# A change to a kernel

A Trainium2 kernel in raw Bass for eight cores. Each change is traced through the code before it is run; then its result is given, and at the end why.

## The inputs

The reference program's inputs, by name, type and shape, before any split over the cores:

~~~text
L0_attn_hidden_states: float32 [2, 4096, 2048]
L0_attn_Wq: float32 [2048, 2048]
L0_attn_Wk: float32 [2048, 512]
L0_attn_Wv: float32 [2048, 512]
L0_attn_Wo: float32 [2048, 2048]
L0_ffn_gate_w: int32 [8192, 2048]
L0_ffn_gate_scale: float32 [8192]
L0_ffn_up_w: int32 [8192, 2048]
L0_ffn_up_scale: float32 [8192]
L0_ffn_down_w: int32 [2048, 8192]
L0_ffn_down_scale: float32 [2048]
~~~

## The kernel

This version passes the check below. Parts that the changes do not touch are left out, as marked.

~~~python
import contextlib
import numpy as np
import ml_dtypes
import concourse.bass as bass
import concourse.mybir as mybir
from concourse.bass_utils import run_bass_kernel_spmd
F32 = mybir.dt.float32
BF16 = mybir.dt.bfloat16
F16 = mybir.dt.float16
I32 = mybir.dt.int32
U16 = mybir.dt.uint16
AF = mybir.ActivationFunctionType
ALU = mybir.AluOpType
AX = mybir.AxisListType
B, S, D = 2, 4096, 2048
HQ, HKV, HD = 16, 4, 128
NCORES = 8
T = 1024
HALO = 512
TK = T + HALO
KC = D // 128
IC = 8192 // 128
NQT = T // 128
EPS = 1e-5
BIG = 1.0e30
HALF = 32
NP = IC // 2
HP = NP // 2
FIN = 12
NIT = HQ * NQT
NPR = 8
LAG = 13
PLAG = 11
NQU = 28
SB0 = 16512
KB = 1024
def build_nc():
    nc = bass.Bass("TRN2", target_bir_lowering=False)
    x_own = nc.dram_tensor("x_own", [KC, 128, T], F32, kind="ExternalInput")
    x_halo = nc.dram_tensor("x_halo", [128, KC * HALO], F32, kind="ExternalInput")
    x_res = nc.dram_tensor("x_res", [NQT, 128, D], F32, kind="ExternalInput")
    masks = nc.dram_tensor("masks", [128, 512], BF16, kind="ExternalInput")
    later = nc.dram_tensor("later", [128, 128], U16, kind="ExternalInput")
    parts = nc.dram_tensor("parts", [128, 1024], BF16, kind="ExternalInput")
    wq_os = nc.dram_tensor("wq_os", [HQ, 128, 2048], F32, kind="ExternalInput")
    wk_os = nc.dram_tensor("wk_os", [HKV, 128, 2048], F32, kind="ExternalInput")
    wv_ks = nc.dram_tensor("wv_ks", [KC, 128, 512], F32, kind="ExternalInput")
    wo_bs = nc.dram_tensor("wo_bs", [4, 128, HQ * 512], F32, kind="ExternalInput")
    wg_is = nc.dram_tensor("wg_is", [IC, 128, 2048], I32, kind="ExternalInput")
    wu_is = nc.dram_tensor("wu_is", [IC, 128, 2048], I32, kind="ExternalInput")
    wd_bs = nc.dram_tensor("wd_bs", [4, 16, 128, 2048], I32, kind="ExternalInput")
    gu_scl = nc.dram_tensor("gu_scl", [128, 128], F32, kind="ExternalInput")
    d_scl = nc.dram_tensor("d_scl", [128, D], F32, kind="ExternalInput")
    ident = nc.dram_tensor("ident", [128, 128], BF16, kind="ExternalInput")
    y1s = nc.dram_tensor("y1s", [NQT, 128, D], F32)
    y_out = nc.dram_tensor("y", [NQT, 128, D], F32, kind="ExternalOutput")
    def at(name, cols, dt, off):
        return nc.alloc_sbuf_tensor_at(name, [128, cols], dt, offset=SB0 + off)
# ... lines 59 to 63 left out
    kT = at("kT", HKV * TK, BF16, 92 * KB)
# ... lines 65 to 67 left out
    msk = at("msk", 512, BF16, 136 * KB)
    prt = at("prt", 1024, BF16, 137 * KB)
    ltr = at("ltr", 128, U16, 139 * KB)
    prb_off = [136 * KB + 6400 + 1280 * i for i in range(6)] + [192 * KB + 512 + 5120 + 1280 * i for i in range(2)]
    prb = [at(f"prb{i}", 512, BF16, prb_off[i]) for i in range(NPR)]
    pT_off = [150 * KB, 155 * KB, 192 * KB + 512]
    pT = [at(f"pT{i}", 5 * 512, BF16, pT_off[i]) for i in range(3)]
    attn = at("attn", HQ * T, BF16, 160 * KB)
# ... lines 76 to 98 left out
    idn = at("idn", 128, BF16, o + 8704)
    mins = [at(f"mins{i}", 1, F32, o + 8960 + 32 * i) for i in range(8)]
# ... lines 101 to 114 left out
    def hcols(c, a, n):
        return ht[c // 4][:, T * (c % 4) + a:T * (c % 4) + a + n]
    with contextlib.ExitStack() as ctx:
        ps = [ctx.enter_context(nc.psum_tensor(f"ps{i}", [128, 1024], F32)) for i in range(4)]
        def bank(b):
            return ps[b // 2][:, 512 * (b % 2):512 * (b % 2) + 512]
        def sem(name):
            return ctx.enter_context(nc.semaphore(name))
# ... lines 123 to 132 left out
        ld_wd = [sem(f"ld_wd{i}") for i in range(4)]
        st_sp = [sem(f"st_sp{i}") for i in range(2)]
        ld_yb = sem("ld_yb")
        st_yb = [sem(f"st_yb{i}") for i in range(2)]
        ld_sy = [sem(f"ld_sy{i}") for i in range(4)]
        ld_wf = [sem(f"ld_wf{i}") for i in range(2)]
        st_y = sem("st_y")
        pe_p, pe_sc, pe_pv, pe_q = sem("pe_p"), sem("pe_sc"), sem("pe_pv"), sem("pe_q")
        pe_wo, pe_m, pe_wd, pe_dt, pe_f = (sem("pe_wo"), sem("pe_m"), sem("pe_wd"), sem("pe_dt"), sem("pe_f"))
        ve_p, ve_min, ve_rec, ve_pv = sem("ve_p"), sem("ve_min"), sem("ve_rec"), sem("ve_pv")
        ve_fold, ve_part = sem("ve_fold"), sem("ve_part")
        po_nm = sem("po_nm")
        ld_pt = [sem(f"ld_pt{i}") for i in range(8)]
        ve_wo, ve_bn, ve_ag, ve_eps, ve_rs, ve_nm, ve_y7 = (sem("ve_wo"), sem("ve_bn"), sem("ve_ag"), sem("ve_eps"),
                                                            sem("ve_rs"), sem("ve_nm"), sem("ve_y7"))
        ve_t3, ve_t2, ve_t4, ve_t1, ve_cw, ve_s = (sem("ve_t3"), sem("ve_t2"), sem("ve_t4"), sem("ve_t1"),
                                                   sem("ve_cw"), sem("ve_s"))
        ve_b, ve_u2, ve_u3, ve_c21, ve_u4, ve_c22, ve_c12 = (sem("ve_b"), sem("ve_u2"), sem("ve_u3"), sem("ve_c21"),
                                                             sem("ve_u4"), sem("ve_c22"), sem("ve_c12"))
        ve_h, ve_cd, ve_dx, ve_da, ve_cf = sem("ve_h"), sem("ve_cd"), sem("ve_dx"), sem("ve_da"), sem("ve_cf")
        ac_p, ac_exp, ac_q, ac_sd, ac_y1, ac_cw, ac_a, ac_sil, ac_yn = (
            sem("ac_p"), sem("ac_exp"), sem("ac_q"), sem("ac_sd"), sem("ac_y1"), sem("ac_cw"), sem("ac_a"),
            sem("ac_sil"), sem("ac_yn"))
        ve_fx, ve_fa, ve_fb, ve_fg, ve_fr, ve_fn, ve_y2 = (
# ... lines 157 to 159 left out
        def qunit(u):
            if u < 4:
                return u, 1
            return 4 + (u - 4) // 8 * 4 + u % 4, (u - 4) // 4 % 2
        Q2, Q3, Q1, Q4 = 0, 2, 4, 6
        def rslot(p, m, r):
            return 4 * (p % 2) + 2 * r + m
        def cslot(p, q, m):
            return (8 * p + q + m) % 12
        def cfree(e, p, k):
            c = 8 * p + k
            if c >= 12:
                q, kk = (c - 12) // 8, (c - 12) % 8
                e.wait_ge(pe_m, 14 * q + (4, 5, 6, 7, 10, 11, 12, 13)[kk] + 1)
            elif k in (2, 3) or c >= 6:
                e.wait_ge(pe_wo, 32)
        def wpos(b, j):
            if (b, j) == (0, 7):
                return 9
            if b == 1 and j < 2:
                return 7 + j
            return 8 * b + j
# ... lines 182 to 184 left out
        WA = 32
        NW = len(slabs)
        @block.tensor
        def _(t):
            def free(b, r):
                if r == 2 or r == 3:
                    t.wait_ge(ve_p, 8 * (r - 1) + b + 1)
                elif b % 2 == 0:
                    t.wait_ge(ve_p, (0, 4, 0, 0, 24)[r] + b // 2 + 1)
                else:
                    t.wait_ge(ac_p, (0, 4, 0, 0, 8)[r] + b // 2 + 1)
            for q in range(2):
                for k in range(8 * q, 8 * q + 8):
                    t.wait_ge(ld_xv[k], 32)
                    for j in range(8):
# ... lines 200 to 203 left out
                        if k == 8 * q + 7:
                            mm.then_inc(pe_p, 1)
                for g in range(HKV):
                    t.wait_ge(ld_wk[q][min(g, 2)], 16 if g < 2 else 32)
                    for tt in range(2):
                        free(2 * g + tt, 2 * q)
                        for k in range(8 * q, 8 * q + 8):
                            mm = t.matmul(bank(2 * g + tt), wk[:, 2048 * g + 128 * k:2048 * g + 128 * k + 128],
                                          xo[:, T * k + 512 * tt:T * k + 512 * tt + 512],
                                          start=(k == 8 * q), stop=(k == 8 * q + 7))
                        mm.then_inc(pe_p, 1)
            for c in range(4):
                t.wait_ge(ld_halo[c // 2], 32)
                for j in range(8):
                    if c == 0:
                        free(j, 3)
                    for k in range(4 * c, 4 * c + 4):
                        xk = xh[:, HALO * k:HALO * k + HALO]
                        if j < 4:
                            mm = t.matmul(bank(j), xk[:, 128 * j:128 * j + 128], wv[:, 512 * k:512 * k + 512],
                                          start=(k == 0), stop=(k == KC - 1))
                        else:
                            mm = t.matmul(bank(j), wk[:, 2048 * (j - 4) + 128 * k:2048 * (j - 4) + 128 * k + 128], xk,
                                          start=(k == 0), stop=(k == KC - 1))
                    if c == 3:
                        mm.then_inc(pe_p, 1)
            for hh in range(4):
                t.wait_ge(ld_wq[hh], 16)
                free(hh, 4)
                for k in range(KC):
                    mm = t.matmul(bank(hh), wq[hh][:, 128 * k:128 * k + 128], xo[:, T * k:T * k + 512],
                                  start=(k == 0), stop=(k == KC - 1))
                mm.then_inc(pe_p, 1)
            def values(m):
                g, qt = m // 8, m % 8
                t.wait_ge(ve_part, 2 * m + 2)
                if m >= 2:
                    t.wait_ge(ve_pv, m - 1)
                for b in range(5):
                    vo = 512 * (qt + b) + 128 * g
                    mm = t.matmul(bank(6 + m % 2), vT[:, vo:vo + 128],
                                  pT[m % 3][:, 512 * b:512 * b + 512], start=(b == 0), stop=(b == 4))
                mm.then_inc(pe_pv, 1)
            def wo_tile(b, j):
                if j == 0 or (b, j) == (1, 2):
                    t.wait_ge(ld_wo[b % 2], (64, 128, 128)[b - 1])
                if b > 1:
                    t.wait_ge(ve_wo, wpos(b - 1, j) + 1)
                elif j < 4:
                    t.wait_ge(ac_exp, NIT)
                elif j < 6:
                    t.wait_ge(ve_wo, wpos(0, j + 2) + 1)
                else:
                    t.wait_ge(ve_pv, 25 + j)
                for h in range(HQ):
                    mm = t.matmul(bank(j), attn[:, T * h + 128 * j:T * h + 128 * j + 128],
                                  wo[b % 2][:, 512 * h:512 * h + 512], start=(h == 0), stop=(h == HQ - 1))
                mm.then_inc(pe_wo, 1)
            t.wait_ge(ld_msk, 64)
            for n in range(NIT + 16):
                if n < NIT:
                    g, qt, hh = n // 32, (n // 4) % 8, n % 4
                    if n < 2:
                        t.wait_ge(ve_p, 29 + n)
                        t.wait_ge(ac_p, 13 + n)
                    if n >= 16 and qt % 4 == 0:
                        t.wait_ge(ac_q, 4 * (n // 16 - 1) + hh + 1)
                    if n >= 2:
                        t.wait_ge(ac_exp, n - 1)
                    ql = qT[g % 2][:, T * hh + 128 * qt:T * hh + 128 * qt + 128]
                    kb = TK * g + 128 * qt
                    sc = ps[n % 2]
                    kl = kT[:, kb:kb + 640].rearrange("p (b q) -> p b q", b=5)
                    t.matmul(sc[:, 256:512].rearrange("p (b q) -> p b q", b=2), ql, kl[:, 0:5:4, :],
                             start=True, stop=(qt >= 4))
                    if qt < 4:
                        t.matmul(sc[:, 256:384], idn[:, :], msk[:, 0:128], start=False, stop=True)
                    mm = t.matmul(sc[:, 512:896], ql, kT[:, kb + 128:kb + 512], start=True, stop=(qt >= 3))
                    if qt < 3:
                        mw = 128 * (3 - qt)
                        mm = t.matmul(sc[:, 512:512 + mw], idn[:, :], msk[:, 128:128 + mw],
                                      start=False, stop=True)
                    mm.then_inc(pe_sc, 1)
                if n >= LAG and n % 4 == LAG % 4 and n - LAG < NIT - 4:
                    values((n - LAG) // 4)
                if n == NIT + 12:
                    wo_tile(1, 0)
                    wo_tile(1, 1)
                    values(NIT // 4 - 1)
                if n < 4 * NQU:
                    u = n // 4
# ... lines 295 to 299 left out
                    for k in range(4 * (n % 4), 4 * (n % 4) + 4):
                        mm = t.matmul(bank(4 + u % 2), wq[h % 12][:, 128 * k:128 * k + 128],
                                      xo[:, T * k + 512 * tt:T * k + 512 * tt + 512],
                                      start=(k == 0), stop=(k == KC - 1))
                    if n % 4 == 3:
                        mm.then_inc(pe_q, 1)
                else:
                    j, part = (n - 4 * NQU) // 4, n % 4
                    if part == 0:
                        t.wait_ge(ld_wo[0], 64)
                        if j < 2:
                            t.wait_ge(ac_q, NQU - 1 + j)
                        else:
                            t.wait_ge(ve_wo, j - 1)
                    if part == 3:
                        t.wait_ge(ve_pv, 25 + j)
                    for h in range(4 * part, 4 * part + 4):
                        mm = t.matmul(bank(4 + j % 2), attn[:, T * h + 128 * j:T * h + 128 * j + 128],
                                      wo[0][:, 512 * h:512 * h + 512], start=(h == 0), stop=(h == HQ - 1))
                    if part == 3:
                        mm.then_inc(pe_wo, 1)
            for b in range(1, 4):
                for j in range(2 if b == 1 else 0, NQT):
                    wo_tile(b, j)
            def empty(p, x):
                if p % HP == 0 and x < 8:
                    if p == 0:
                        t.wait_ge(ve_wo, 24 + x + 1)
                    else:
                        t.wait_ge(ve_dx, 24 + x + 1)
                    return
                q, y = (14 * p + x - 8) // 14, (14 * p + x - 8) % 14
                reader = (ac_a, ve_b, ve_u2, ve_u3, ve_c21, ve_c22, ve_c12)[y // 2]
                t.wait_ge(reader, 2 * q + y % 2 + 1)
            def product(p, x, w, y):
                for k in range(8):
                    mm = t.matmul(bank((14 * p + x) % 8), w[:, 128 * k:128 * k + 128],
                                  y[:, 512 * k:512 * k + 512], start=(k == 0), stop=(k == 7))
                mm.then_inc(pe_m, 1)
            def pair(p):
                for m in range(2):
                    t.wait_ge(ac_cw, 2 * p + m + 1)
                    empty(p, m)
                    if p == 0 and m == 0:
                        for j in range(4):
                            t.wait_ge(ld_tr[j], 16)
# ... lines 346 to 380 left out
            def down(lo, hi, q):
                for d in range(lo, hi):
                    _, b, ss = stages[d]
                    for n, s in enumerate(ss):
# ... lines 385 to 388 left out
                        for j in range(8):
# ... lines 390 to 404 left out
                            if n == len(ss) - 1:
                                mm.then_inc(pe_dt, 1)
                            if n < len(ss) - 1 and j == 7:
                                mm.then_inc(pe_wd, 1)
            for p in range(HP):
                pair(p)
# ... lines 411 to 414 left out
            for j in range(NQT):
                for b in range(4):
# ... lines 417 to 430 left out
                    if (j, b) == (NQT - 1, 3):
                        t.wait_ge(ve_fx, 25)
                        for q in range(2):
                            for c in range(FIN):
                                w = wdf[9 + c // 4][:, 512 * (c % 4) + 256 * q:512 * (c % 4) + 256 * q + 256]
                                mm = t.matmul(bank(7 - 7 * q)[:, 0:256],
                                              hcols(20 + c, 128 * j, 128), w, start=(c == 0), stop=(c == FIN - 1))
                            mm.then_inc(pe_f, 1)
                    else:
                        mm.then_inc(pe_f, 1)
        def slab_read(e, w):
            d, _, _ = slabs[w]
            if w == first_slab[d] + len(stages[d][2]) - 1:
                e.wait_ge(pe_dt, 8 * d + 8)
            else:
                e.wait_ge(pe_wd, w + 1 - d)
        @block.vector
        def _(v):
            def cen2(p, m):
                r = rslot(p, m, 1)
                v.wait_ge(ld_gu[r], 16 * (p // 2 + 1))
                v.tensor_scalar(raw[r][:, :], raw[r][:, :], -128.0, None, ALU.add).then_inc(ve_cw, 1)
            def quarter(p, m, i, k):
                return raw[rslot(p, m, i - 1)][:, 1024 * (k - 1):1024 * k]
            def sum1(p, m):
                v.wait_ge(ve_cw, 2 * p + m + 1)
                cfree(v, p, Q1 + m)
                if p > 0:
                    v.wait_ge(ve_s, 8 * p)
                v.tensor_tensor(cmb[cslot(p, Q1, m)][:, :], quarter(p, m, 2, 1), quarter(p, m, 2, 2),
                                ALU.add).then_inc(ve_s, 1)
            def sum2(p, m):
                v.wait_ge(ac_cw, 2 * p + m + 1)
                v.wait_ge(ve_s, 8 * p + m + 1)
                cfree(v, p, Q2 + m)
                v.tensor_tensor(cmb[cslot(p, Q2, m)][:, :], cmb[cslot(p, Q1, m)][:, :], quarter(p, m, 1, 1),
                                ALU.subtract).then_inc(ve_s, 1)
            def sum3(p, m):
                cfree(v, p, Q3 + m)
                v.tensor_tensor(cmb[cslot(p, Q3, m)][:, :], quarter(p, m, 1, 1), quarter(p, m, 2, 1),
                                ALU.subtract).then_inc(ve_s, 1)
            def sum4(p, m):
                v.wait_ge(ve_s, 8 * p + 2 + m + 1)
                cfree(v, p, Q4 + m)
                v.tensor_tensor(cmb[cslot(p, Q4, m)][:, :], quarter(p, m, 1, 2), cmb[cslot(p, Q2, m)][:, :],
                                ALU.subtract).then_inc(ve_s, 1)
            def cen_wd(w):
                v.wait_ge(ld_wd[w % 4], 16 * (w // 4 + 1))
                v.tensor_scalar(wd[w % 4][:, :], wd[w % 4][:, :], -128.0, None, ALU.add).then_inc(ve_cd, 1)
            def cen_wf(n):
                v.wait_ge(ld_wf[n // 6], 96)
                v.tensor_scalar(wdf[n][:, :], wdf[n][:, :], -128.0, None, ALU.add).then_inc(ve_cf, 1)
            for j in range(0, 8, 2):
                v.wait_ge(pe_p, j + 1)
                v.tensor_copy(pv[j][:, :], bank(j)).then_inc(ve_p, 1)
            for j in range(0, 8, 2):
                v.wait_ge(pe_p, 8 + j + 1)
                v.tensor_copy(pk[j][:, :], bank(j)).then_inc(ve_p, 1)
            for j in range(8):
                v.wait_ge(pe_p, 16 + j + 1)
                if j % 2 == 0:
                    v.wait_ge(ve_p, j // 2 + 1)
                else:
                    v.wait_ge(ac_p, j // 2 + 1)
                v.tensor_tensor(vT[:, 512 * (4 + j):512 * (4 + j) + 512], pv[j][:, :], bank(j),
                                ALU.add).then_inc(ve_p, 1)
            for j in range(8):
                v.wait_ge(pe_p, 24 + j + 1)
                if j % 2 == 0:
                    v.wait_ge(ve_p, 4 + j // 2 + 1)
                else:
                    v.wait_ge(ac_p, 4 + j // 2 + 1)
                a = TK * (j // 2) + HALO + 512 * (j % 2)
                v.tensor_tensor(kT[:, a:a + 512], pk[j][:, :], bank(j), ALU.add).then_inc(ve_p, 1)
            for j in (0, 2):
                v.wait_ge(pe_p, 32 + j + 1)
                v.tensor_copy(vT[:, 512 * j:512 * j + 512], bank(j)).then_inc(ve_p, 1)
            for g in (0, 2):
                v.wait_ge(pe_p, 36 + g + 1)
                v.tensor_copy(kT[:, TK * g:TK * g + HALO], bank(4 + g)).then_inc(ve_p, 1)
            for hh in (0, 2):
                v.wait_ge(pe_p, 40 + hh + 1)
                v.tensor_scalar(qT[0][:, T * hh:T * hh + 512], bank(hh), -1.0 / HD, None,
                                ALU.mult).then_inc(ve_p, 1)
            def attn_out(m):
                g, qt = m // 8, m % 8
                v.wait_ge(pe_pv, m + 1)
                out = attn[:, T * 4 * g:T * 4 * g + 4 * T].rearrange("p (h q) -> p h q", h=4)
                v.tensor_copy(out[:, :, 128 * qt:128 * qt + 128],
                              bank(6 + m % 2).rearrange("p (h q) -> p h q", h=4)).then_inc(ve_pv, 1)
            def add_wo(b, j):
                if b == 0:
                    v.wait_ge(ld_xr0[j], 16)
                else:
                    v.wait_ge(ld_xr[b - 1][j // 4], 64)
                v.wait_ge(pe_wo, wpos(b, j) + 1)
                sl = Sx[j][:, 512 * b:512 * b + 512]
                v.tensor_tensor(sl, sl, bank(j if b > 0 else 4 + j % 2), ALU.add).then_inc(ve_wo, 1)
            def own_keys(m):
                for r in range(4):
                    v.wait_ge(ld_pt[4 * (m % 2) + r], 16 * (m // 2 + 1))
                v.tensor_tensor(pT[m % 3][:, 2048:2560], pT[m % 3][:, 0:512], prt[:, 0:512],
                                ALU.mult).then_inc(ve_part, 1)
            def far_keys(m):
                v.wait_ge(ve_part, 2 * m + 1)
                v.tensor_tensor(pT[m % 3][:, 0:512], pT[m % 3][:, 0:512], prt[:, 512:1024],
                                ALU.mult).then_inc(ve_part, 1)
            v.wait_ge(ld_msk, 64)
            for n in range(NIT + 14):
                if n < NIT:
                    sc = ps[n % 2]
                    v.wait_ge(pe_sc, n + 1)
                    v.copy_predicated(sc[:, 384:512], ltr[:, :], sc[:, 256:384]).then_inc(ve_fold, 1)
                if n >= PLAG and n % 4 == PLAG % 4 and n - PLAG < NIT:
                    own_keys((n - PLAG) // 4)
                if n < NIT:
                    v.wait_ge(ve_fold, n + 1)
                    v.tensor_reduce(mins[n % 8][:, :], sc[:, 384:896], AX.X, ALU.min).then_inc(ve_min, 1)
                if n >= PLAG and n % 4 == PLAG % 4 and n - PLAG < NIT:
                    far_keys((n - PLAG) // 4)
                if 1 <= n < NIT + 1:
                    m = n - 1
                    v.wait_ge(ac_exp, m + 1)
                    v.reciprocal(rec[m % 8][:, :], sums[m % 8][:, :]).then_inc(ve_rec, 1)
                if n > LAG and n % 4 == (LAG + 1) % 4 and n - LAG - 1 < NIT - 4:
                    attn_out((n - LAG - 1) // 4)
                if n >= 117 and n % 4 == 1:
                    add_wo(0, (n - 117) // 4)
            add_wo(1, 0)
            add_wo(1, 1)
            attn_out(NIT // 4 - 1)
            add_wo(0, NQT - 1)
            for j in range(NQT):
                v.wait_ge(ve_wo, wpos(0, j) + 1)
                v.bn_stats(bst[j][:, 0:6], Sx[j][:, 0:512]).then_inc(ve_bn, 1)
            for b in range(1, 3):
                for j in range(NQT):
                    if b > 1 or j > 1:
                        add_wo(b, j)
                    v.wait_ge(ve_wo, wpos(b, j) + 1)
                    v.bn_stats(bst[j][:, 6 * b:6 * b + 6], Sx[j][:, 512 * b:512 * b + 512]).then_inc(ve_bn, 1)
                    if b == 2 and j >= 6:
                        cen2(0, j - 6)
            for m in range(2):
# ... lines 575 to 596 left out
            def tok(buf, j):
                return buf.rearrange("p (k q) -> p k q", k=8)[:, :, 128 * j:128 * j + 128]
            yB11, yB21 = yA[:, 0:4096], yA[:, 4096:8192]
            yB12, yB22 = yC[:, 0:4096], yC[:, 4096:8192]
            def t3_t2(j):
                v.wait_ge(ld_tr[4 + j], 16 if j < 3 else 32)
                v.tensor_tensor(tok(yT3[:, :], j), tok(yB22, j), tok(yB12, j), ALU.subtract).then_inc(ve_t3, 1)
                v.wait_ge(ve_t3, j + 1)
                if j == 0:
                    for i in range(4):
                        v.wait_ge(ld_tr[i], 16)
                v.tensor_tensor(tok(yT2[:, :], j), tok(yT3[:, :], j), tok(yB11, j), ALU.add).then_inc(ve_t2, 1)
            def c11(p, m):
                v.wait_ge(pe_m, 14 * p + 2 + m + 1)
                v.wait_ge(ac_a, 2 * p + m + 1)
                if p > 0:
                    if m == 0:
                        v.wait_ge(ac_sil, 4 * p - 3)
                    else:
                        v.wait_ge(ve_h, 4 * p - 3)
                if p == HP:
                    v.wait_ge(st_yb[0], 256)
                v.tensor_tensor(rb[m][:, :], ra[m][:, :], bank((14 * p + 2 + m) % 8), ALU.add).then_inc(ve_b, 1)
            def u2(p, m):
                v.wait_ge(pe_m, 14 * p + 4 + m + 1)
                v.wait_ge(ve_b, 2 * p + m + 1)
                v.tensor_tensor(ra[m][:, :], ra[m][:, :], bank((14 * p + 4 + m) % 8), ALU.add).then_inc(ve_u2, 1)
            def u3(p, m):
                v.wait_ge(pe_m, 14 * p + 6 + m + 1)
                v.wait_ge(ve_u2, 2 * p + m + 1)
                if p > 0:
                    if m == 0:
                        v.wait_ge(ac_sil, 4 * p - 1)
                    else:
                        v.wait_ge(ve_h, 4 * p - 1)
                if p == HP:
                    v.wait_ge(st_yb[1], 256)
                v.tensor_tensor(rc[m][:, :], ra[m][:, :], bank((14 * p + 6 + m) % 8), ALU.add).then_inc(ve_u3, 1)
            def c21(p, m):
                v.wait_ge(pe_m, 14 * p + 8 + m + 1)
                v.wait_ge(ve_u3, 2 * p + m + 1)
                if p > 0:
                    if m == 0:
                        v.wait_ge(ac_sil, 4 * p - 2)
                    else:
                        v.wait_ge(ve_h, 4 * p - 2)
                v.tensor_tensor(rd[m][:, :], rc[m][:, :], bank((14 * p + 8 + m) % 8),
                                ALU.subtract).then_inc(ve_c21, 1)
            def u4_c22(p, m):
                v.wait_ge(pe_m, 14 * p + 10 + m + 1)
                v.wait_ge(ve_u3, 2 * p + m + 1)
                v.tensor_tensor(ra[m][:, :], ra[m][:, :], bank((14 * p + 10 + m) % 8), ALU.add).then_inc(ve_u4, 1)
                v.wait_ge(ve_c21, 2 * p + m + 1)
                v.tensor_tensor(rc[m][:, :], rc[m][:, :], bank((14 * p + 10 + m) % 8), ALU.add).then_inc(ve_c22, 1)
            def c12(p, m):
                v.wait_ge(pe_m, 14 * p + 12 + m + 1)
                v.wait_ge(ve_u4, 2 * p + m + 1)
                v.tensor_tensor(ra[m][:, :], ra[m][:, :], bank((14 * p + 12 + m) % 8), ALU.add).then_inc(ve_c12, 1)
# ... lines 655 to 751 left out
            def evac(d, j, b):
                v.wait_ge(pe_dt, 8 * d + j + 1)
                if 8 * d + j >= 2:
                    v.wait_ge(ve_da, 8 * d + j - 1)
                v.tensor_tensor(tmp[j % 2][:, :], bank(j), dsc[:, 512 * b:512 * b + 512],
                                ALU.mult).then_inc(ve_dx, 1)
            def accum(d, j, b):
                v.wait_ge(ve_dx, 8 * d + j + 1)
                if d < 4:
                    v.wait_ge(ac_yn, 8 * d + j + 1)
                    sl = ybk[j][:, :]
                else:
                    v.wait_ge(ld_sy[b], 128)
                    sl = Sy[j][:, 512 * b:512 * b + 512]
                v.tensor_tensor(sl, sl, tmp[j % 2][:, :], ALU.add).then_inc(ve_da, 1)
# ... lines 767 to 796 left out
            NF = 4 * NQT
            def stats(n):
                j, b = n // 4, n % 4
                v.wait_ge(po_fa, n + 1)
                dst = bsl if j == NQT - 1 else bst[j]
                v.bn_stats(dst[:, 6 * b:6 * b + 6], Sy[j][:, 512 * b:512 * b + 512]).then_inc(ve_fb, 1)
            def norm(j):
                v.wait_ge(ve_fb, 4 * j + 4 if j < NQT - 1 else 4 * j + 5)
                v.bn_aggr(mv[j][:, :], bst[j][:, :] if j < NQT - 1 else bsl[:, :]).then_inc(ve_fg, 1)
                v.wait_ge(ac_fs, j + 1)
                v.reciprocal(rs[j][:, :], sd[j][:, :]).then_inc(ve_fr, 1)
                v.wait_ge(ve_fr, j + 1)
                v.scalar_tensor_tensor(nm[j][:, :], mv[j][:, 0:1], -1.0, rs[j][:, :], ALU.mult,
                                       ALU.mult).then_inc(ve_fn, 1)
# ... lines 811 to 843 left out
        def _(s):
            for j in range(1, 8, 2):
                s.wait_ge(pe_p, j + 1)
                s.copy(pv[j][:, :], bank(j)).then_inc(ac_p, 1)
            for j in range(1, 8, 2):
                s.wait_ge(pe_p, 8 + j + 1)
                s.copy(pk[j][:, :], bank(j)).then_inc(ac_p, 1)
            for j in (1, 3):
                s.wait_ge(pe_p, 32 + j + 1)
                s.copy(vT[:, 512 * j:512 * j + 512], bank(j)).then_inc(ac_p, 1)
            for g in (1, 3):
                s.wait_ge(pe_p, 36 + g + 1)
                s.copy(kT[:, TK * g:TK * g + HALO], bank(4 + g)).then_inc(ac_p, 1)
            for hh in (1, 3):
                s.wait_ge(pe_p, 40 + hh + 1)
                s.activation(qT[0][:, T * hh:T * hh + 512], bank(hh), AF.Copy, bias=0.0,
                             scale=-1.0 / HD).then_inc(ac_p, 1)
            for n in range(NIT):
                if n >= 4 and n % 4 == 0 and n <= 4 * NQU:
                    u = n // 4 - 1
                    h, tt = qunit(u)
                    s.wait_ge(pe_q, u + 1)
                    s.activation(qT[(h // 4) % 2][:, T * (h % 4) + 512 * tt:T * (h % 4) + 512 * tt + 512],
                                 bank(4 + u % 2), AF.Copy, bias=0.0, scale=-1.0 / HD).then_inc(ac_q, 1)
                s.wait_ge(ve_min, n + 1)
                if n >= NPR:
                    s.wait_ge(ld_pt[n % 8], 16 * (n // 8))
                s.activation(prb[n % NPR][:, :], ps[n % 2][:, 384:896], AF.Exp, bias=mins[n % 8][:, :],
                             scale=-1.0, accum_out=sums[n % 8][:, :]).then_inc(ac_exp, 1)
            def spill(j):
                s.dma_start(y1s[j, :, :], Sx[j][:, :]).then_inc(st_sp[min(j // 2, 1)], 16)
            def cen1(p, m):
                r = rslot(p, m, 0)
                s.wait_ge(ld_gu[r], 16 * (p // 2 + 1))
                s.activation(raw[r][:, :], raw[r][:, :], AF.Copy, bias=-128.0, scale=1.0).then_inc(ac_cw, 1)
            def spill_block(j, b):
                s.dma_start(y1s[j, :, 512 * b:512 * b + 512], Sx[j][:, 512 * b:512 * b + 512]).then_inc(st_sp[0], 16)
            for b in range(3):
                s.wait_ge(ve_wo, wpos(b, 0) + 1)
# ... lines 883 to 886 left out
            for n in range(NQT):
                s.wait_ge(ve_ag, n + 1)
                s.activation(sd[n][:, :], mv[n][:, 1:2], AF.Sqrt, bias=eps[:, :]).then_inc(ac_sd, 1)
                if n == 0:
                    spill_block(0, 3)
# ... lines 892 to 894 left out
                e = D if n < NQT - 1 else 1024
                s.activation(y1b[n][:, 0:e], Sx[n][:, 0:e], AF.Identity, bias=nm1[n][:, :],
                             scale=rs1[n][:, :]).then_inc(ac_y1, 1)
            s.wait_ge(ld_scl, 16)
            def copy_a(p, m):
                s.wait_ge(pe_m, 14 * p + m + 1)
                if p > 0:
                    if m == 0:
                        s.wait_ge(ac_sil, 4 * p)
                    else:
                        s.wait_ge(ve_h, 4 * p)
                if p == HP:
                    s.wait_ge(st_yb[0], 256)
                s.copy(ra[m][:, :], bank((14 * p + m) % 8)).then_inc(ac_a, 1)
            def sil_of(p, x):
                i = 2 * p + (0, 1, 1, 0)[x]
                s.wait_ge((ve_b, ve_c21, ve_c22, ve_c12)[x], 2 * p + 1)
                src = (rb, rd, rc, ra)[x][0][:, :]
                if 4 * p + x >= 2:
                    s.wait_ge(ve_h, 4 * p + x - 1)
                if p == HP and x == 0:
                    s.wait_ge(ve_da, 32)
                s.activation(sil[x % 2][:, :], src, AF.Silu, bias=0.0, scale=gus[:, i:i + 1]).then_inc(ac_sil, 1)
            def spair(p):
                copy_a(p, 0)
# ... lines 920 to 946 left out
            for j in range(NQT):
                s.wait_ge(ve_fg, j + 1)
                s.activation(sd[j][:, :], mv[j][:, 1:2], AF.Sqrt, bias=eps[:, :]).then_inc(ac_fs, 1)
                s.wait_ge(ve_fn, j + 1)
                for a, e in ((0, 1024), (1024, 2048)) if j < NQT - 1 else ((1536, 2048),):
                    yl = Sy[j][:, a:e]
                    s.activation(yl, yl, AF.Identity, bias=nm[j][:, :], scale=rs[j][:, :]).then_inc(ac_y2, 1)
                    if j == NQT - 1:
                        s.wait_ge(ac_y2, 2 * j + 1)
                        s.dma_start(y_out[j, :, a:e], yl).then_inc(st_y, 16)
        @block.gpsimd
        def _(g):
            for q in range(2):
# ... lines 960 to 962 left out
                for i in range(HKV):
                    a = 1024 * q
                    g.dma_start(wk[:, 2048 * i + a:2048 * i + a + 1024],
                                wk_os[i, :, a:a + 1024]).then_inc(ld_wk[q][min(i, 2)], 16)
            for i in range(4):
                g.dma_start(xh[:, 4 * HALO * i:4 * HALO * i + 4 * HALO],
# ... lines 969 to 974 left out
            def xr(b, j):
                g.dma_start(Sx[j][:, 512 * b:512 * b + 512],
                            x_res[j, :, 512 * b:512 * b + 512]).then_inc(ld_xr0[j] if b == 0 else ld_xr[b - 1][j // 4], 16)
            for n in range(NIT):
                g.wait_ge(ve_rec, n + 1)
                g.tensor_scalar(prb[n % NPR][:, :], prb[n % NPR][:, :], rec[n % 8][:, :], 1.0, ALU.mult,
                                ALU.mult).then_inc(po_nm, 1)
# ... lines 982 to 1001 left out
            def gu(p, x):
                src = wg_is if x % 2 == 0 else wu_is
                r = 4 * (p % 2) + x
                g.dma_start(raw[r][:, :], src[2 * p + x // 2, :, :]).then_inc(ld_gu[r], 16)
            g.wait_ge(pe_pv, 32)
            for i in range(8):
                g.wait_ge(ld_pt[i], 256)
            for b in range(2, 4):
                g.wait_ge(pe_wo, (10, 16)[b - 2])
# ... lines 1011 to 1023 left out
            def first_free(p):
                g.wait_ge(pe_m, 14 * p + 4)
                g.wait_ge(ve_s, 8 * p + 8)
            def second_free(p):
                g.wait_ge(pe_m, 14 * p + 10)
            def wds(w):
                if w >= 4:
                    slab_read(g, w - 4)
                _, b, sl = slabs[w]
                g.dma_start(wd[w % 4][:, :], wd_bs[b, sl, :, :]).then_inc(ld_wd[w % 4], 16)
# ... lines 1034 to 1056 left out
            def wfs(n):
                g.dma_start(wdf[n][:, :], wd_bs[n // 3, 13 + n % 3, :, :]).then_inc(ld_wf[n // 6], 16)
# ... lines 1059 to 1083 left out
        def _(sy):
            sy.wait_ge(ld_xv[KC - 1], 32)
            sy.dma_start(msk[:, :], masks[:, :]).then_inc(ld_msk, 16)
            sy.dma_start(idn[:, :], ident[:, :]).then_inc(ld_msk, 16)
            sy.dma_start(ltr[:, :], later[:, :]).then_inc(ld_msk, 16)
            sy.dma_start(prt[:, :], parts[:, :]).then_inc(ld_msk, 16)
            for n in range(NIT):
                m = n // 4
                sy.wait_ge(po_nm, n + 1)
                if m >= 3:
                    sy.wait_ge(pe_pv, m - 2)
                out = pT[m % 3][:, :].rearrange("p (b h q) -> p b h q", b=5, h=4)
                sy.dma_start_transpose(out[:, 0:4, n % 4, :], prb[n % NPR][:, :]).then_inc(ld_pt[n % 8], 16)
            sy.wait_ge(pe_pv, 32)
            for i in range(8):
                sy.wait_ge(ld_pt[i], 256)
            sy.dma_start(gus[:, :], gu_scl[:, :]).then_inc(ld_scl, 16)
            for j in range(NQT - 1):
                dst = (yA if j < 4 else yC)[:, :].rearrange("p (k q) -> p k q", k=KC)
                sy.wait_ge(ac_y1, j + 1)
                sy.dma_start_transpose(dst[:, :, 128 * (j % 4):128 * (j % 4) + 128], y1b[j][:, :]).then_inc(ld_tr[j], 16)
            dst = yC[:, :].rearrange("p (k q) -> p k q", k=KC)
# ... lines 1106 to 1143 left out
def _prep_shared(inp):
# ... lines 1145 to 1154 left out
    def oslab(W, oc):
        return np.ascontiguousarray(W.reshape(KC, 128, oc, 128).transpose(2, 1, 0, 3).reshape(oc, 128, KC * 128))
    def islab(W):
        return np.ascontiguousarray(W.reshape(IC, 128, KC, 128).transpose(0, 3, 2, 1).reshape(IC, 128, KC * 128))
# ... lines 1159 to 1165 left out
    parts = np.tile(np.stack([later.T == 0, later.T == 1])[:, :, None, :], (1, 1, 4, 1))
# ... lines 1167 to 1170 left out
def _mk_masks(part):
    return np.full((128, 512), BIG if part == 0 else 0.0, np.float32).astype(ml_dtypes.bfloat16)
def _prep_core(x, c):
    b, part = c // 4, c % 4
    tok0 = T * part
    xb = np.asarray(x)[b]
    x_res = np.ascontiguousarray(xb[tok0:tok0 + T].reshape(NQT, 128, D))
    x_own = np.ascontiguousarray(xb[tok0:tok0 + T].T.reshape(KC, 128, T))
    halo = np.zeros((HALO, D), np.float32)
    if part:
        halo[:] = xb[tok0 - HALO:tok0]
    x_halo = np.ascontiguousarray(halo.T.reshape(KC, 128, HALO).transpose(1, 0, 2).reshape(128, KC * HALO))
    return dict(x_own=x_own, x_res=x_res, x_halo=x_halo, masks=_mk_masks(part))
# ... lines 1184 to 1199 left out
~~~

## The check

Each version is built for the chip and then run in the instruction-level simulator with its race detector on. The run must end, and the outputs must be finite and agree with the reference within bounds. A version can fail by a data race, a semaphore race, a deadlock, NaN or inf, wrong values, a read of memory that it has not written, or a refusal by the build. The simulator fills memory that was never written with NaN and refuses most reads of bytes that still belong to an earlier tile.

## Change 1, to the kernel above

~~~diff
--- before.py
+++ after.py
@@ -139,7 +139,7 @@
         st_y = sem("st_y")
         pe_p, pe_sc, pe_pv, pe_q = sem("pe_p"), sem("pe_sc"), sem("pe_pv"), sem("pe_q")
         pe_wo, pe_m, pe_wd, pe_dt, pe_f = (sem("pe_wo"), sem("pe_m"), sem("pe_wd"), sem("pe_dt"), sem("pe_f"))
-        ve_p, ve_min, ve_rec, ve_pv = sem("ve_p"), sem("ve_min"), sem("ve_rec"), sem("ve_pv")
+        ve_p, ve_min, ve_rec, ac_pv = sem("ve_p"), sem("ve_min"), sem("ve_rec"), sem("ac_pv")
         ve_fold, ve_part = sem("ve_fold"), sem("ve_part")
         po_nm = sem("po_nm")
         ld_pt = [sem(f"ld_pt{i}") for i in range(8)]
@@ -238,7 +238,7 @@
                 g, qt = m // 8, m % 8
                 t.wait_ge(ve_part, 2 * m + 2)
                 if m >= 2:
-                    t.wait_ge(ve_pv, m - 1)
+                    t.wait_ge(ac_pv, m - 1)
                 for b in range(5):
                     vo = 512 * (qt + b) + 128 * g
                     mm = t.matmul(bank(6 + m % 2), vT[:, vo:vo + 128],
@@ -254,7 +254,7 @@
                 elif j < 6:
                     t.wait_ge(ve_wo, wpos(0, j + 2) + 1)
                 else:
-                    t.wait_ge(ve_pv, 25 + j)
+                    t.wait_ge(ac_pv, 25 + j)
                 for h in range(HQ):
                     mm = t.matmul(bank(j), attn[:, T * h + 128 * j:T * h + 128 * j + 128],
                                   wo[b % 2][:, 512 * h:512 * h + 512], start=(h == 0), stop=(h == HQ - 1))
@@ -263,26 +263,27 @@
             for n in range(NIT + 16):
                 if n < NIT:
                     g, qt, hh = n // 32, (n // 4) % 8, n % 4
-                    if n < 2:
-                        t.wait_ge(ve_p, 29 + n)
-                        t.wait_ge(ac_p, 13 + n)
+                    if n == 0:
+                        t.wait_ge(ve_p, 29)
+                        t.wait_ge(ac_p, 14)
+                    if n == 2:
+                        t.wait_ge(ve_p, 30)
                     if n >= 16 and qt % 4 == 0:
                         t.wait_ge(ac_q, 4 * (n // 16 - 1) + hh + 1)
-                    if n >= 2:
-                        t.wait_ge(ac_exp, n - 1)
+                    if n >= 3:
+                        t.wait_ge(ac_exp, n - 2)
                     ql = qT[g % 2][:, T * hh + 128 * qt:T * hh + 128 * qt + 128]
                     kb = TK * g + 128 * qt
-                    sc = ps[n % 2]
-                    kl = kT[:, kb:kb + 640].rearrange("p (b q) -> p b q", b=5)
-                    t.matmul(sc[:, 256:512].rearrange("p (b q) -> p b q", b=2), ql, kl[:, 0:5:4, :],
-                             start=True, stop=(qt >= 4))
-                    if qt < 4:
-                        t.matmul(sc[:, 256:384], idn[:, :], msk[:, 0:128], start=False, stop=True)
-                    mm = t.matmul(sc[:, 512:896], ql, kT[:, kb + 128:kb + 512], start=True, stop=(qt >= 3))
+                    sc, far = bank(n % 3), bank(3)[:, 0:128]
+                    t.matmul(sc, ql, kT[:, kb + 128:kb + 640], start=True, stop=(qt >= 3))
                     if qt < 3:
                         mw = 128 * (3 - qt)
-                        mm = t.matmul(sc[:, 512:512 + mw], idn[:, :], msk[:, 128:128 + mw],
-                                      start=False, stop=True)
+                        t.matmul(sc[:, 0:mw], idn[:, :], msk[:, 128:128 + mw], start=False, stop=True)
+                    if n >= 1:
+                        t.wait_ge(ve_fold, n)
+                    mm = t.matmul(far, ql, kT[:, kb:kb + 128], start=True, stop=(qt >= 4))
+                    if qt < 4:
+                        mm = t.matmul(far, idn[:, :], msk[:, 0:128], start=False, stop=True)
                     mm.then_inc(pe_sc, 1)
                 if n >= LAG and n % 4 == LAG % 4 and n - LAG < NIT - 4:
                     values((n - LAG) // 4)
@@ -312,7 +313,7 @@
                         else:
                             t.wait_ge(ve_wo, j - 1)
                     if part == 3:
-                        t.wait_ge(ve_pv, 25 + j)
+                        t.wait_ge(ac_pv, 25 + j)
                     for h in range(4 * part, 4 * part + 4):
                         mm = t.matmul(bank(4 + j % 2), attn[:, T * h + 128 * j:T * h + 128 * j + 128],
                                       wo[0][:, 512 * h:512 * h + 512], start=(h == 0), stop=(h == HQ - 1))
@@ -512,12 +513,6 @@
                 v.wait_ge(pe_p, 40 + hh + 1)
                 v.tensor_scalar(qT[0][:, T * hh:T * hh + 512], bank(hh), -1.0 / HD, None,
                                 ALU.mult).then_inc(ve_p, 1)
-            def attn_out(m):
-                g, qt = m // 8, m % 8
-                v.wait_ge(pe_pv, m + 1)
-                out = attn[:, T * 4 * g:T * 4 * g + 4 * T].rearrange("p (h q) -> p h q", h=4)
-                v.tensor_copy(out[:, :, 128 * qt:128 * qt + 128],
-                              bank(6 + m % 2).rearrange("p (h q) -> p h q", h=4)).then_inc(ve_pv, 1)
             def add_wo(b, j):
                 if b == 0:
                     v.wait_ge(ld_xr0[j], 16)
@@ -526,39 +521,38 @@
                 v.wait_ge(pe_wo, wpos(b, j) + 1)
                 sl = Sx[j][:, 512 * b:512 * b + 512]
                 v.tensor_tensor(sl, sl, bank(j if b > 0 else 4 + j % 2), ALU.add).then_inc(ve_wo, 1)
-            def own_keys(m):
+            def far_keys(m):
                 for r in range(4):
                     v.wait_ge(ld_pt[4 * (m % 2) + r], 16 * (m // 2 + 1))
-                v.tensor_tensor(pT[m % 3][:, 2048:2560], pT[m % 3][:, 0:512], prt[:, 0:512],
+                if m >= 3:
+                    v.wait_ge(pe_pv, m - 2)
+                v.tensor_tensor(pT[m % 3][:, 0:512], pT[m % 3][:, 2048:2560], prt[:, 512:1024],
                                 ALU.mult).then_inc(ve_part, 1)
-            def far_keys(m):
+            def own_keys(m):
                 v.wait_ge(ve_part, 2 * m + 1)
-                v.tensor_tensor(pT[m % 3][:, 0:512], pT[m % 3][:, 0:512], prt[:, 512:1024],
+                v.tensor_tensor(pT[m % 3][:, 2048:2560], pT[m % 3][:, 2048:2560], prt[:, 0:512],
                                 ALU.mult).then_inc(ve_part, 1)
             v.wait_ge(ld_msk, 64)
             for n in range(NIT + 14):
                 if n < NIT:
-                    sc = ps[n % 2]
+                    sc, far = bank(n % 3), bank(3)[:, 0:128]
                     v.wait_ge(pe_sc, n + 1)
-                    v.copy_predicated(sc[:, 384:512], ltr[:, :], sc[:, 256:384]).then_inc(ve_fold, 1)
+                    v.copy_predicated(sc[:, 384:512], ltr[:, :], far).then_inc(ve_fold, 1)
+                if n >= PLAG and n % 4 == PLAG % 4 and n - PLAG < NIT:
+                    far_keys((n - PLAG) // 4)
+                if n < NIT:
+                    v.wait_ge(ve_fold, n + 1)
+                    v.tensor_reduce(mins[n % 8][:, :], sc, AX.X, ALU.min).then_inc(ve_min, 1)
                 if n >= PLAG and n % 4 == PLAG % 4 and n - PLAG < NIT:
                     own_keys((n - PLAG) // 4)
-                if n < NIT:
-                    v.wait_ge(ve_fold, n + 1)
-                    v.tensor_reduce(mins[n % 8][:, :], sc[:, 384:896], AX.X, ALU.min).then_inc(ve_min, 1)
-                if n >= PLAG and n % 4 == PLAG % 4 and n - PLAG < NIT:
-                    far_keys((n - PLAG) // 4)
-                if 1 <= n < NIT + 1:
-                    m = n - 1
+                if 2 <= n < NIT + 2:
+                    m = n - 2
                     v.wait_ge(ac_exp, m + 1)
                     v.reciprocal(rec[m % 8][:, :], sums[m % 8][:, :]).then_inc(ve_rec, 1)
-                if n > LAG and n % 4 == (LAG + 1) % 4 and n - LAG - 1 < NIT - 4:
-                    attn_out((n - LAG - 1) // 4)
                 if n >= 117 and n % 4 == 1:
                     add_wo(0, (n - 117) // 4)
             add_wo(1, 0)
             add_wo(1, 1)
-            attn_out(NIT // 4 - 1)
             add_wo(0, NQT - 1)
             for j in range(NQT):
                 v.wait_ge(ve_wo, wpos(0, j) + 1)
@@ -858,7 +852,17 @@
                 s.wait_ge(pe_p, 40 + hh + 1)
                 s.activation(qT[0][:, T * hh:T * hh + 512], bank(hh), AF.Copy, bias=0.0,
                              scale=-1.0 / HD).then_inc(ac_p, 1)
-            for n in range(NIT):
+            def attn_out(m):
+                g, qt = m // 8, m % 8
+                s.wait_ge(pe_pv, m + 1)
+                out = attn[:, T * 4 * g:T * 4 * g + 4 * T].rearrange("p (h q) -> p h q", h=4)
+                s.copy(out[:, :, 128 * qt:128 * qt + 128],
+                       bank(6 + m % 2).rearrange("p (h q) -> p h q", h=4)).then_inc(ac_pv, 1)
+            for n in range(NIT + 14):
+                if n > LAG and n % 4 == (LAG + 1) % 4 and n - LAG - 1 < NIT - 4:
+                    attn_out((n - LAG - 1) // 4)
+                if n >= NIT:
+                    continue
                 if n >= 4 and n % 4 == 0 and n <= 4 * NQU:
                     u = n // 4 - 1
                     h, tt = qunit(u)
@@ -868,8 +872,9 @@
                 s.wait_ge(ve_min, n + 1)
                 if n >= NPR:
                     s.wait_ge(ld_pt[n % 8], 16 * (n // 8))
-                s.activation(prb[n % NPR][:, :], ps[n % 2][:, 384:896], AF.Exp, bias=mins[n % 8][:, :],
+                s.activation(prb[n % NPR][:, :], bank(n % 3), AF.Exp, bias=mins[n % 8][:, :],
                              scale=-1.0, accum_out=sums[n % 8][:, :]).then_inc(ac_exp, 1)
+            attn_out(NIT // 4 - 1)
             def spill(j):
                 s.dma_start(y1s[j, :, :], Sx[j][:, :]).then_inc(st_sp[min(j // 2, 1)], 16)
             def cen1(p, m):
@@ -1093,7 +1098,7 @@
                 if m >= 3:
                     sy.wait_ge(pe_pv, m - 2)
                 out = pT[m % 3][:, :].rearrange("p (b h q) -> p b h q", b=5, h=4)
-                sy.dma_start_transpose(out[:, 0:4, n % 4, :], prb[n % NPR][:, :]).then_inc(ld_pt[n % 8], 16)
+                sy.dma_start_transpose(out[:, 1:5, n % 4, :], prb[n % NPR][:, :]).then_inc(ld_pt[n % 8], 16)
             sy.wait_ge(pe_pv, 32)
             for i in range(8):
                 sy.wait_ge(ld_pt[i], 256)
~~~

### Trace

1. Hunks in order.
- Semaphore `ve_pv` is replaced by `ac_pv`. The waits in `values`, `wo_tile` and the part-3 output tiles follow it.
- PE scores move from `ps[n % 2]` to `bank(n % 3)` (banks 0 to 2, blocks 1 to 4). Block 0 goes to `bank(3)[:, 0:128]`. The first waits, `ac_exp` and a new `ve_fold` wait change.
- DVE loses `attn_out`. `far_keys` now runs first and writes `pT` block 0 from block 4, and `own_keys` scales block 4 in place. The fold, the reduce and the reciprocal lag change.
- ACT gains `attn_out`, with its loop extended to `NIT + 14`, and exp reads `bank(n % 3)`.
- The SP transpose targets `out[:, 1:5, ...]`.
- Partly or wholly left out: several ranges, among them lines 295-299 (the waits of the q units). Nothing is assumed of them.

2. First trips, PSUM hand-over. `ve_p` counts 4+4+8+8+2+2+2 = 30, so 29 is the q copy from bank 0 and 30 the one from bank 2. `ac_p` counts 4+4+2+2+2 = 14, so 13 is bank 1 and 14 is bank 3. At n=0 PE writes banks 0 and 3 after `ve_p` 29 and `ac_p` 14. At n=1 bank 1 is covered by 14, and at n=2 `t.wait_ge(ve_p, 30)` covers bank 2. The `qT[0]` heads 0 to 3 are released by the same values. `kT` is complete at `ve_p` 28 and `ac_p` 12. Banks 4 to 7 were last read at or below those counts too.

3. Can PE overwrite a score bank still in use? n=3 writes bank 0 after `ac_exp` 1, which is exp 0. Exp 0 waited on `ve_min` 1, and the reduce behind it waited on `ve_fold` 1. For n=64 the wait is 62, meaning exp 61, and 61%3 = 64%3 = 1. For n=127 it is exp 124, again the same bank. Every earlier reader and the fold's write are behind that value.

4. Can PE overwrite the single far bank early? For n>=1 `t.wait_ge(ve_fold, n)` demands fold n-1, the bank's only reader. DVE reads far n after `pe_sc` n+1, carried by the last far matmul of the trip. The Trainium skill's page on TensorE states that matmuls complete in program order, so this increment covers the score and mask matmuls as well. No two engines meet in bank 3.

5. Accumulation flags. The score matmul has `start=True` in its own bank, and the mask follows there with `start=False`. The far matmul clears only bank 3, since the Trainium skill's page on PSUM confines the clear to the output's own 2 KiB bank. Widths are 512 and 128, within one bank. For g=3, qt=7 the key slice ends at 4608+896+640 = 6144 = `HKV * TK`.

6. Values and layout. The columns of `sc` are now blocks 1, 2, 3, 4. Halo blocks satisfy qt+b<4, so b runs from 1 to 3-qt, which is columns `0:mw`. The fold writes 384:512, block 4, where `later` selects far keys. Exp covers all 512 columns, as the sum needs. The transpose puts them in `pT` blocks 1 to 4. `far_keys` forms block 0 as folded × far part, and `own_keys` then keeps the own part of block 4. `values` uses b=0 to 4 in that meaning. The transpose destination offset is 1024 bytes, a multiple of 32.

7. Is the folded block destroyed before the far copy is taken? `far_keys(m)` increments `ve_part` to 2m+1, and `own_keys` waits for exactly that before its in-place write. `values` waits for 2m+2. The new write of `pT[0:512]` against the reads of `values(m-3)` has its own `v.wait_ge(pe_pv, m - 2)`. The SP queue holds the same wait for blocks 1 to 4, and `values(m-3)` itself followed both key multiplies of m-3.

8. Reciprocal lag. m runs from 0 to 127 over n=2 to 129, inside the loop's 142 trips. Reduce n rewrites `mins[n % 8]`; trip n-1 has waited for exp n-3, so exp n-8 is finished. `sums` slot n%8 is rewritten by exp n after `ld_pt` of n-8, which followed Pool's scaling and reciprocal n-8. Reciprocal m follows exp m, so `rec` slot m%8 is free by the same chain.

9. Does the lag starve anyone? `far_keys(m)` at n=4m+11 needs reciprocals through 4m+3, and trip 4m+10 already issued 4m+8. Exp n needs transpose n-8, whose reciprocal is in DVE trip n-6. That transpose needs at most `values` of about trip n-7 on PE. All point backwards.

10. `attn_out` on ACT. At ACT trip 4m+14 it waits for `pe_pv` m+1, from PE trip 4m+13. PE needs exp 4m+10, fold 4m+12 and `own_keys(m)` from DVE trip 4m+11, and ACT issued exp 4m+13 earlier. `values(m)` waits for `ac_pv` m-1, which is `attn_out(m-2)`, the same bank. At ACT n=16 the q copy of unit 3 needs PE trip 15, while score n=19 needs that copy; this does not cycle. `s.copy` from PSUM to bf16 SBUF is legal for ScalarE.

11. Tail. PE n=115 waits for `ac_pv` 25, from ACT trip 110, and its `values(24)` was at PE trip 109. n=139 takes 31. At n=140 `wo_tile(1,0)` and `(1,1)` write banks 0 and 1 after `ac_exp` 128. Tiles 2 and 3 use banks 2 and 3, whose last fold precedes exp 127. `values(31)` then fills bank 7, and the ACT `attn_out(31)` follows its loop. n=143 waits for `ac_pv` 32, and tile (1,7) also waits for 32 before reusing bank 7.

12. Has DVE lost an order others needed? `add_wo(0, 7)` waits for `pe_wo` 10, which PE gives after `ac_pv` 32. DVE trip 117+4j waits for PE trip 115+4j, and PE there needs only fold 114+4j. `add_wo(1, 0)` needs count 8, which PE gives before `values(31)`. ACT reaches its `ve_wo` waits only after `attn_out(31)`, which needs no later DVE work.

13. Names and counts. No printed use of `ve_pv` remains. `ac_pv` has one incrementing engine in order, and each `ld_pt` slot has one transpose in flight, since exp n waits for n-8.

14. Weighing. No fault was found in the printed lines. The riskiest new access is PE's write of the single bank 3 against the fold's read, closed by `t.wait_ge(ve_fold, n)`. The `pT` block 0 write is closed by `v.wait_ge(pe_pv, m - 2)`. The forecast is that the version passes; the remaining doubt lies in the left-out lines.

Verdict before the run: it passes the check (chance of passing: 88 in 100).

### Result

The version passed the check. It also gave the right result on a Trainium2 chip.

## Why change 1 passed

A near version failed with a data race:

~~~text
PsumBankConflict: PSUM bank conflict (core 0): DVE READ(ps1) and the earlier PE WRITE(ps1) both use PSUM bank 3, partitions 0-31, and nothing orders them: the earlier instruction is PE instruction #466 and engine DVE is only synchronized with PE instructions through #452.
Prior Instruction I-819 :  PE Matmult out=[dt.float32@ps1_set+768:[[1024, 128], [1, 128]]] in=[dt.bfloat16@msk_63_set:[[512, 128], [1, 128]], dt.bfloat16@idn_187_set:[[128, 128], [1, 128]]] start_tensor_calc=False stop_tensor_calc=True tile_size=(128, 128) tile_position=(0, 0) 
[cut]
~~~

From that version to this one:

~~~diff
--- before.py
+++ after.py
@@ -275,12 +275,14 @@
                     ql = qT[g % 2][:, T * hh + 128 * qt:T * hh + 128 * qt + 128]
                     kb = TK * g + 128 * qt
-                    sc, far = bank(n % 3), bank(3)[:, 128 * (n % 3):128 * (n % 3) + 128]
-                    t.matmul(far, ql, kT[:, kb:kb + 128], start=True, stop=(qt >= 4))
-                    if qt < 4:
-                        t.matmul(far, idn[:, :], msk[:, 0:128], start=False, stop=True)
-                    mm = t.matmul(sc, ql, kT[:, kb + 128:kb + 640], start=True, stop=(qt >= 3))
+                    sc, far = bank(n % 3), bank(3)[:, 0:128]
+                    t.matmul(sc, ql, kT[:, kb + 128:kb + 640], start=True, stop=(qt >= 3))
                     if qt < 3:
                         mw = 128 * (3 - qt)
-                        mm = t.matmul(sc[:, 0:mw], idn[:, :], msk[:, 128:128 + mw], start=False, stop=True)
+                        t.matmul(sc[:, 0:mw], idn[:, :], msk[:, 128:128 + mw], start=False, stop=True)
+                    if n >= 1:
+                        t.wait_ge(ve_fold, n)
+                    mm = t.matmul(far, ql, kT[:, kb:kb + 128], start=True, stop=(qt >= 4))
+                    if qt < 4:
+                        mm = t.matmul(far, idn[:, :], msk[:, 0:128], start=False, stop=True)
                     mm.then_inc(pe_sc, 1)
                 if n >= LAG and n % 4 == LAG % 4 and n - LAG < NIT - 4:
@@ -534,5 +536,5 @@
             for n in range(NIT + 14):
                 if n < NIT:
-                    sc, far = bank(n % 3), bank(3)[:, 128 * (n % 3):128 * (n % 3) + 128]
+                    sc, far = bank(n % 3), bank(3)[:, 0:128]
                     v.wait_ge(pe_sc, n + 1)
                     v.copy_predicated(sc[:, 384:512], ltr[:, :], far).then_inc(ve_fold, 1)
~~~

The place most likely to break was bank 3. Block 0 of every score trip now goes to `bank(3)[:, 0:128]`, where the previous trip's `copy_predicated` may still be reading.

PE's `ac_exp` wait, n-2, reaches only exp n-3, so it leaves folds n-1 and n-2 unordered with the new write. `t.wait_ge(ve_fold, n)` closes this: it requires fold n-1, and the score matmul runs ahead of the wait. In the other direction, DVE waits for `pe_sc` n+1, now carried by the last far matmul.

The near version rotated `far` through `128 * (n % 3)` and had no `ve_fold` wait on PE. The message names a PE write at `ps1_set+768`, that is bank 3, columns 256:384, fed by `idn` and `msk`: the far mask of a trip with n%3 = 2. The DVE read of bank 3 was ordered only through PE #452, the write being #466. From trip 0's last score matmul to trip 2's far mask the printed loop issues 4 + 4 + 4 + 2 = 14 matmuls, which is the distance from #452 to #466. That fits fold 0 (columns 0:128) against trip 2, on different columns.

The deciding rule is on the skill's PSUM page and in the message: engines conflict by bank and 32-partition quadrant, so separate columns protect nothing.

The trace in hindsight. Step 4 decided it, by requiring fold n-1 before bank 3 is rewritten.

False: step 12, "PE there needs only fold 114+4j". Trip 115+4j also waits for `ac_pv` 25+j, and while n < 128 for `ac_exp` 113+4j; for j = 4 to 6 (trips 131, 135, 139) no score is issued, so no fold wait exists. The conclusion survives: those counts come from earlier trips. Steps 9 and 10 also overreach at the tail: reciprocal 4m+8 does not exist for m = 30 and 31, and for m = 29 and 30 (PE trips 129 and 133) PE issues no score, so it has no exp or fold wait there, and exp 4m+13 does not exist. Both conclusions survive, since by then every reciprocal and exp has been issued.

Step 1's "waits of the q units" is a guess about left-out lines. Step 6's meaning of `later` leans on left-out preparation, though the printed `parts` line supports it.

The pass settles step 14's doubt about left-out lines for this check; the reported chip run settles the result there.

To carry over. When a score block moves to a single PSUM bank shared by successive trips, check that the writer waits for the previous trip's reader of that bank, whatever columns each uses.
